# A change to a kernel

A Trainium2 kernel in Tile. Each change is traced through the code before it is run; then its result is given, and at the end why.

## The inputs

From the reference program:

~~~python
kernel_name = 'mk_adaln_d2_jaxref_r8_4f40ed'
~~~

The reference program's inputs, by name, type and shape:

~~~text
L0_attn_x: float32 [16, 512, 128]
L0_attn_w_attn: float32 [128, 384]
L0_attn_w_proj: float32 [128, 128]
L0_ffn_W_r: float32 [128, 128]
L0_ffn_W_k: float32 [128, 128]
L0_ffn_W_v: float32 [128, 128]
L0_ffn_mu_r: float32 [128]
L0_ffn_mu_k: float32 [128]
L0_c: float32 [16, 128]
L0_wmod: float32 [128, 768]
L1_attn_Wq: float32 [128, 128]
L1_attn_Wk: float32 [128, 128]
L1_attn_Wv: float32 [128, 128]
L1_attn_Wg: float32 [128, 128]
L1_attn_Wo: float32 [128, 128]
L1_attn_gn_w: float32 [128]
L1_attn_gn_b: float32 [128]
L1_ffn_Wqkv: float32 [384, 128]
L1_ffn_bqkv: float32 [384]
L1_ffn_Wo: float32 [128, 128]
L1_ffn_bo: float32 [128]
L1_ffn_g1: float32 [128]
L1_ffn_be1: float32 [128]
L1_ffn_g2: float32 [128]
L1_ffn_be2: float32 [128]
L1_ffn_Wg: float32 [8, 128]
L1_ffn_W1: float32 [8, 128, 512]
L1_ffn_b1: float32 [8, 512]
L1_ffn_W2: float32 [8, 512, 128]
L1_ffn_b2: float32 [8, 128]
L1_c: float32 [16, 128]
L1_wmod: float32 [128, 768]
~~~

## The kernel

This version passes the check below. Parts that the changes do not touch are left out, as marked.

~~~python
import math
from contextlib import ExitStack
import numpy as np
import concourse.bass as bass
import concourse.tile as tile
from concourse import mybir
from concourse._compat import with_exitstack
from concourse.masks import make_identity
F32 = mybir.dt.float32
BF16 = mybir.dt.bfloat16
U32, I32 = mybir.dt.uint32, mybir.dt.int32
AF = mybir.ActivationFunctionType
ALU = mybir.AluOpType
AX = mybir.AxisListType
P = 128
B, T, C = 16, 512, 128
NH, HD = 16, 8
MH, MD = 4, 32
NE, DF = 8, 512
NFC = DF // P
NBLK = 16
CH = 32
NCH = T // CH
NG = T // P
NC = P // CH
HV = HD + 1
RG, RH = 4, 4
# ... lines 28 to 33 stand in the diff
LN_EPS = 1e-5
# ... lines 35 to 51 stand in the diff
B_C1, B_WMOD1, B_Q, B_K, B_V, B_G, B_O, B_QKV, B_O2, B_GATE, B_END = np.cumsum(
# ... lines 53 to 62 stand in the diff
    c = np.zeros((P, K_END), f32)
    r = np.arange(P)
    c[:, K_BLK : K_BLK + P] = r[:, None] // HD == r[None, :] // HD
    c[:, K_OWN : K_OWN + RH * HV] = r[:, None] % RH == np.arange(RH * HV)[None, :] // HV
    c[:, K_HEAD : K_HEAD + RH] = r[:, None] % RH == np.arange(RH)[None, :]
    c[:, K_CAUSAL : K_CAUSAL + CH] = r[:, None] % CH <= np.arange(CH)[None, :]
    c[:, K_RANK : K_RANK + NE] = NE - np.arange(NE, dtype=f32)
    same = r[:, None] % DUO // B == r[None, :] % DUO // B
    c[:, K_MASK : K_MASK + P] = np.where(same, f32(0.0), f32(NEG))
    time = np.arange(T).reshape(NC, NG, CH).transpose(1, 0, 2).ravel()
    inv_freq = f32(1.0) / f32(10000.0) ** (np.arange(0, HD, 2, dtype=f32) / f32(HD))
    freqs = inv_freq[r % (RH * HD) // RH % (HD // 2)][:, None] * time.astype(f32)[None, :]
    head = r // (RH * HD) * RH + r % RH
    gamma = 1.0 - 2.0 ** (-5.0 - head.astype(np.float64))
    decay = gamma[:, None] ** (time.astype(np.float64) - T // 2)[None, :]
    for a, by in enumerate((decay * HD**-0.5, 1.0 / decay)):
        c[:, K_COS + a * T : K_COS + (a + 1) * T] = np.cos(freqs) * by
# ... lines 80 to 92 stand in the diff
def queued(chains, apart, width):
    chains, whole, running, begin, free = iter(chains), [], [], 0.0, 0.0
    until = dict.fromkeys("PVAG", 0.0)
    while True:
        while len(whole) < width and (steps := next(chains, None)) is not None:
            chain = Chain(steps, max(begin, free))
            whole.append(chain)
            running.append(chain)
            begin = chain.ready + apart
        if not running:
            return
        first = min(running, key=lambda chain: chain.ready)
        took = next(first.steps, None)
        if took is None:
            running.remove(first)
            if first.of is None:
# ... lines 109 to 118 stand in the diff
            running.remove(first)
            running += [Chain(steps, first.ready, first) for steps in took]
            continue
        for stage in took.split(";"):
            ends = [first.ready]
            for part in stage.split("|"):
                engine, us = part.lstrip("+")[0], float(part.lstrip("+")[1:])
                end = max(first.ready, until.get(engine, 0.0)) + us
                if engine in until:
                    until[engine] = end
# ... lines 129 to 145 stand in the diff
    mm = nc.tensor.matmul
    tt, ts = nc.vector.tensor_tensor, nc.vector.tensor_scalar
# ... lines 148 to 154 stand in the diff
    vec_sb = cp.tile([P, NVEC], F32, name="vec_sb")
    con = cp.tile([P, K_END], F32, name="con")
    wb_sb = cp.tile([P, B_END], F32, name="wb_sb")
    nc.scalar.dma_start(out=wa_sb, in_=wa)
    nc.scalar.dma_start(out=con, in_=const)
    nc.scalar.dma_start(out=vec_sb, in_=vec)
    nc.scalar.dma_start(out=wb_sb, in_=wb)
    blocks = ExitStack()
    wk = blocks.enter_context(tc.tile_pool(name="work", bufs=1))
    rp = blocks.enter_context(tc.tile_pool(name="rec", bufs=1))
    p1 = blocks.enter_context(tc.tile_pool(name="ps1", bufs=1, space=bass.MemoryType.PSUM))
    def bank_at(n):
        return p1.tile([P, T], F32, tag=f"bank{n}", name="bank")
    turn = [0]
# ... lines 169 to 171 left out
    def own(b, shape, tag, bufs=1):
        return wk.tile(shape, F32, tag=f"{tag}{b % WIDTH}", name=tag, bufs=bufs)
    def of_set(a, shape, tag):
        return wk.tile(shape, F32, tag=f"{tag}_{a}", name=tag, bufs=1)
    def work(tag, b, bufs=1):
        return own(b, [P, T], tag, bufs)
    free_values, free_sets, free_scores = list(range(NVAL)), list(range(NATT)), [0]
    free_banks = list(range(NBANK))
    def taken(free):
        while not free:
            yield "D0.5"
        return free.pop(0)
    held = {}
    def banks(n):
        while len(free_banks) < n:
            yield "D0.5"
        got = []
        for _ in range(n):
            at = free_banks.pop(0)
            t = bank_at(at)
            held[id(t)] = (at, t)
            got.append(t)
        return got
    def bank():
        (t,) = yield from banks(1)
        return t
    def back(*tiles):
        for t in tiles:
            free_banks.append(held.pop(id(t))[0])
# ... lines 201 to 204 left out
    X = {b: loaded(b) for b in range(WIDTH)}
    def wcol(sb, at, n=C):
        return sb[:, at : at + n]
    def v(i):
        return vec_sb[:, i : i + 1]
    def groups(t):
        return t.rearrange("p (g m) -> p g m", m=P)
    ident = cp.tile([P, P], F32, name="ident")
# ... lines 213 to 217 left out
    lneps = cp.tile([P, 1], F32, name="lneps")
    nc.gpsimd.memset(lneps, LN_EPS)
    eps4 = cp.tile([P, NG], F32, name="eps4")
    nc.gpsimd.memset(eps4, LN_EPS)
    power = cp.tile([P, NG], F32, name="power")
# ... lines 223 to 231 left out
    for n in range(NVAL):
# ... lines 233 to 241 left out
        v_rows.append(dp.tile([CH, NCH, NH * HV], F32, name=f"v_rows{n}"))
# ... lines 243 to 266 left out
    def modulation(sb, at_c, at_w, name):
# ... lines 268 to 271 left out
        ps = next_bank()
# ... lines 273 to 284 left out
        for i in (2, 5):
# ... lines 286 to 289 left out
            size = cp.tile([P, B], F32, name=f"{name}_a{i}")
            stt(size, g, -1.0, g, ALU.mult, ALU.max)
            stt(g, size, 0.25, sign, ALU.max, ALU.mult)
        return m
    mod0 = modulation(wa_sb, A_C0, A_WMOD0, "mod0")
    mod1 = modulation(wb_sb, B_C1, B_WMOD1, "mod1")
    gbe2 = cp.tile([P, B], F32, name="gbe2")
    ts(gbe2, mod1[:, 5, :], v(V_BE2), None, ALU.mult)
# ... lines 298 to 304 stand in the diff
        for n, m in enumerate(some):
            nc.tensor.transpose(ps[0:B, n * C : (n + 1) * C], m, ident)
        nc.vector.tensor_copy(
# ... lines 308 to 313 stand in the diff
    ts(wend[:, 2], wcol(wb_sb, B_O), 0.5, None, ALU.mult)
    def apart(group, inst):
        tc.declare_no_dep(inst, group=group, reason="rows of different tokens")
        tc.add_to_no_dep_group(group, inst)
    def normed(b, xn):
        st = own(b, [P, NG, 6], "st")
        mv = own(b, [P, NG, 2], "mv")
        for g in range(NG):
# ... lines 322 to 325 left out
        rs = own(b, [P, NG], "rs")
# ... lines 327 to 339 left out
    def turned(xn, b, m, i, dst, parts):
        ps = yield from bank()
        for g in range(NG):
            nc.tensor.transpose(parts(ps)[:, g], xn[:, g, :], ident)
        yield "P0.9"
        nc.scalar.activation(
            dst, ps, AF.Identity, bias=m[:, i, b : b + 1], scale=m[:, i + 1, b : b + 1]
        )
        back(ps)
        yield "A0.8"
    def norm(b, m, i, dst, parts):
# ... lines 351 to 370 stand in the diff
        return ch % NG * NC + ch // NG
    def by_token(ps, src, w):
        for g in range(NG):
            mm(
                groups(ps)[:, g, :],
                lhsT=groups(src)[:, g, :],
# ... lines 377 to 380 left out
    def spread_values(b, h, wv, a):
        vt, vh, vc, vr = values[a], v_heads[a], v_chunks[a], v_rows[a]
        v_ps = yield from bank()
# ... lines 384 to 390 left out
        rows = vt.rearrange("p g n k -> p g (n k)")
# ... lines 392 to 394 left out
        for c in range(NC):
            at = slice(c * CH, (c + 1) * CH)
# ... lines 397 to 403 left out
    def masked(a, k):
        t = of_set(a, [P, NCH, RH, CH], "kh")
        for n in range(RH):
            nc.scalar.activation(
# ... lines 408 to 410 left out
                scale=con[:, K_HEAD + n : K_HEAD + n + 1],
            )
        return t
    def attended(b, own_values, q, k):
        vh, vc = v_heads[own_values], v_chunks[own_values]
        own_set = yield from taken(free_sets)
        state, o_ps = states[own_set], []
# ... lines 418 to 581 left out
        o_ps, halves = yield from attended(b, own_values, *qk)
# ... lines 583 to 613 left out
        mm(k_ps, lhsT=wcol(wa_sb, A_K), rhs=xk, start=True, stop=True)
# ... lines 615 to 617 left out
        nc.scalar.activation(th, r_ps, AF.Tanh, scale=0.5)
# ... lines 619 to 662 left out
        nc.scalar.activation(gate, g_ps, AF.Tanh, scale=0.5)
# ... lines 664 to 667 left out
        o_ps, halves = yield from attended(b, own_values, *qk)
# ... lines 669 to 694 left out
    def router_weights():
# ... lines 696 to 720 left out
        for at, n, rhs in ((0, C, ident), (C, NE, wgc[:, 0, :])):
# ... lines 722 to 731 left out
        back(wo_ps, bo_ps)
        yield "V0.5"
    def both_layers(b):
        w = yield from linear_attention(b)
        yield from channel_mix(b, w)
        yield from retention(b, w)
        res, xn = work("ex", b), groups(work("q", b))
# ... lines 739 to 784 stand in the diff
        k_own.append(t)
# ... lines 786 to 791 stand in the diff
        return [t[:, 0 : 2 * CE].rearrange("p (g k) -> p g k", k=CE) for t in ps]
    def attention(i):
# ... lines 794 to 810 stand in the diff
        q = work("q")
        nc.scalar.activation(q, qk_ps[0], AF.Identity, bias=v(V_BQ))
        ko, ao = k_own[i % 2], att_own[i % 2]
        for n in range(MH):
            rows = slice(n * MD, (n + 1) * MD)
            src = duos(qk_ps[1])[rows]
            if n % 2:
                ts(ko[rows, :, n], src, vec_sb[rows, V_BK : V_BK + 1], None, ALU.add)
            else:
# ... lines 820 to 826 stand in the diff
                lhsT=groups(h)[:, g],
                rhs=w_end[:, 1],
                start=True,
                stop=True,
            )
        yield "P1.2|A2.1|V1.5"
# ... lines 833 to 842 stand in the diff
                mm(
                    s_ps[d * DUO : (d + 1) * DUO, g * P : (g + 1) * P],
                    lhsT=q[:, t0 : t0 + DUO],
                    rhs=ko[:, g * ND + d].rearrange("p n m -> p (n m)"),
                    start=True,
                    stop=True,
                )
        yield "A0.9|P1.9"
        sc = work("sc")
        stt(
            groups(sc),
            groups(s_ps),
            1.0 / math.sqrt(MD),
            mask.unsqueeze(1).to_broadcast([P, 4, P]),
# ... lines 857 to 863 stand in the diff
            duos(sc), duos(sc), top.unsqueeze(2).to_broadcast([P, MH * 4, DUO]), ALU.subtract
        )
# ... lines 866 to 872 stand in the diff
        nc.gpsimd.tensor_tensor(
            duos(sc), duos(sc), tot.unsqueeze(2).to_broadcast([P, MH * 4, DUO]), ALU.mult
        )
        yield "G1.1"
        att = work("att")
        nc.vector.transpose(att, sc)
        yield "V0.7"
        for d in range(ND):
# ... lines 881 to 887 stand in the diff
                    ot_ps[n * MD : (n + 1) * MD, g * P : (g + 1) * P],
                    lhsT=vt[:, g, n * MD : (n + 1) * MD],
                    rhs=ao[:, g * MH + n].rearrange("p d m -> p (d m)"),
                    start=True,
                    stop=True,
                )
# ... lines 894 to 901 stand in the diff
                lhsT=groups(o)[:, g],
                rhs=w_end[:, 0],
                start=True,
                stop=True,
            )
        yield "P1.2"
# ... lines 908 to 931 stand in the diff
            nc.vector.bn_stats(st[:, g, :], r[:, g, 0:C])
        for g in range(4):
            nc.vector.bn_aggr(mv[:, g, :], st[:, g, :])
        yield "V1.8"
        rs = small([P, 4], "r_rs")
        nc.gpsimd.tensor_tensor(rs, mv[:, :, 1], eps4, ALU.add)
        nc.gpsimd.tensor_tensor(rs, rs, power, ALU.pow)
        yield "G1.3"
# ... lines 940 to 955 stand in the diff
            r[:, :, C:],
            rs.unsqueeze(2).to_broadcast([P, 4, NE]),
            ALU.mult,
        )
        nc.vector.tensor_tensor(
            eq, eq, wgc[:, 1, :].unsqueeze(1).to_broadcast([P, 4, NE]), ALU.add
        )
        top = small([P, 4], "top4")
        nc.vector.tensor_reduce(top, eq, AX.X, ALU.max)
        yield "A1.6|V0.6"
        nc.vector.tensor_tensor(
            eq, eq, top.unsqueeze(2).to_broadcast([P, 4, NE]), ALU.is_equal
        )
        nc.vector.tensor_tensor(
            eq, eq, wcol(con, K_RANK, NE).unsqueeze(1).to_broadcast([P, 4, NE]), ALU.mult
        )
        first, hot = small([P, 4], "first"), small([P, 4, NE], "hot", BF16)
        nc.vector.tensor_reduce(first, eq, AX.X, ALU.max)
        yield "V0.6"
# ... lines 975 to 982 stand in the diff
        yield "P0.3"
# ... lines 984 to 990 stand in the diff
            cnt.rearrange("p e g -> p (e g)"),
            0.0,
            ALU.mult,
# ... lines 994 to 999 stand in the diff
            pos,
            pos_ps[:, 0 : 4 * NE].rearrange("p (g e) -> p g e", e=NE),
# ... lines 1002 to 1191 stand in the diff
                a_ps[:, a * P : (a + 1) * P],
                AF.Identity,
# ... lines 1194 to 1214 stand in the diff
    a = {name: np.asarray(value) for name, value in inputs.items()}
    def packed(*columns):
        return np.ascontiguousarray(np.concatenate(columns, axis=1))
    natural = np.arange(C).reshape(RG, RH, HD)
    by_i = natural.transpose(0, 2, 1).ravel()
# ... lines 1220 to 1243 left out
    vec = packed(
        *(
            a[name].reshape(-1, C).T
            for name in (
                "L0_ffn_mu_r",
                "L0_ffn_mu_k",
                "L1_attn_gn_w",
                "L1_attn_gn_b",
                "L1_ffn_bqkv",
                "L1_ffn_bo",
                "L1_ffn_g1",
# ... lines 1255 to 1270 stand in the diff
    )
    arrays = {
        "x": np.ascontiguousarray(a["L0_attn_x"]),
        "wa": wa,
        "wb": wb,
        "vec": vec,
        "wex": experts,
# ... lines 1278 to 1280 left out
    args = [
        nc.dram_tensor(
# ... lines 1283 to 1286 left out
    args.append(nc.dram_tensor("out_x", (B, T, C), F32, kind="ExternalOutput").ap())
# ... lines 1288 to 1293 left out
~~~

## The check

Each version is built for the chip and then run in the instruction-level simulator with its race detector on. The run must end, and the outputs must be finite and agree with the reference within bounds. A version can fail by a data race, a semaphore race, a deadlock, NaN or inf, wrong values, a read of memory that it has not written, or a refusal by the build. The simulator fills memory that was never written with NaN and refuses most reads of bytes that still belong to an earlier tile. Tile gives a tile its slot at its first write; tiles of one tag take their slots in the order in which the code first writes them, while other ready work may be reordered; a deadlock over slots is found when the kernel is built.

## Change 1, to the kernel above

~~~diff
--- before.py
+++ after.py
@@ -28,6 +28,7 @@
 GRP = 8
 DUO = 2 * B
 WIDTH = 4
+NTILE = 4
 NBANK = 6
 NVAL, NATT = 3, 2
 ND = P // DUO
@@ -35,17 +36,19 @@
 DEN_EPS = 1e-6
 NEG = -1e30
 TS = 2 * P
-NFULL = B * T // TS
-NSLOT = NFULL + NE - 1
-REGION = B * T
-R_X, R_G, R_RES, R_END = np.cumsum([0, C, C, C]).tolist()
-E_W1, E_W2, E_NB1, E_OUT, E_END = np.cumsum([0, DF, DF, NFC, 1]).tolist()
-NONE = 1e6
+REGION = B * T + TS
+SPARE = NE * REGION
+FIRST, PICKS = 5, 2
+NPAIR = (B * T // TS) - PICKS * (NBLK - FIRST + 1)
+NSLOT = NPAIR + NE - 1
+NPART = NPAIR * 2
+R_X, R_ID, R_G, R_RES, R_END = np.cumsum([0, C, 1, C, C]).tolist()
+E_W1, E_W2, E_B1, E_B2, E_END = np.cumsum([0, DF, DF, NFC, 1]).tolist()
+NONE = 1 << 20
 V_MUR, V_MUK, V_GNW, V_GNB, V_BQ, V_BK, V_BV, V_BO, V_G1, V_BE1, V_G2, V_BE2 = range(12)
-V_B2 = 12
-V_B1 = V_B2 + NE
-NVEC = V_B1 + NE * NFC
+NVEC = 12
 NMOD = 7
+NGATE = NMOD - 1
 A_C0, A_WMOD0, A_ATTN, A_PROJ, A_R, A_K, A_V, A_END = np.cumsum(
     [0, B, 6 * C, 3 * C, C, C, C, C]
 ).tolist()
@@ -53,10 +56,10 @@
     [0, B, 6 * C, C, C, C, C, C, 3 * C, C, NE]
 ).tolist()
 (
-    K_BLK, K_OWN, K_HEAD, K_CAUSAL, K_RANK, K_MASK, K_COS, K_SIN, K_TRI, K_TOK, K_ROW, K_FILL, K_REG,
-    K_EXP, K_END,
+    K_BLK, K_OWN, K_HEAD, K_CAUSAL, K_RANK, K_MASK, K_COS, K_SIN, K_TRI, K_TOK, K_SLOT, K_FILL, K_REG,
+    K_NEXT, K_TIE, K_EXP, K_END,
 ) = np.cumsum(
-    [0, P, RH * HV, RH, CH, NE, P, 2 * T, 2 * T, P, 8 * NBLK, 1, T * B // P, 2 * NE, 2 * NE]
+    [0, P, RH * HV, RH, CH, NE, P, 2 * T, 2 * T, P, 4 * NBLK, NSLOT, NPART, NE, 2 * NE, 2 * NE, 2 * NE]
 ).tolist()
 def constants():
     f32 = np.float32
@@ -80,13 +83,17 @@
         c[:, K_SIN + a * T : K_SIN + (a + 1) * T] = np.sin(freqs) * by
     c[:, K_TRI : K_TRI + P] = r[:, None] < r[None, :]
     group = np.arange(4 * NBLK)
-    c[:, K_TOK : K_TOK + 8 * NBLK : 2] = (r % B * T + r // B)[:, None] + GRP * group[None, :]
-    c[:, K_TOK + 1 : K_TOK + 8 * NBLK : 2] = r[:, None] + P * group[None, :]
-    c[:, K_ROW] = r
-    c[:, K_FILL : K_FILL + T * B // P] = P * np.arange(T * B // P)
-    c[:, K_REG : K_REG + 2 * NE] = REGION * (np.arange(2 * NE) % NE)
-    c[:, K_EXP : K_EXP + 2 * NE] = np.arange(2 * NE) % NE
+    c[:, K_TOK : K_TOK + 4 * NBLK] = (r % B * T + r // B)[:, None] + GRP * group[None, :]
+    c[:, K_SLOT : K_SLOT + NSLOT] = np.arange(NSLOT)
+    c[:, K_FILL : K_FILL + NPART] = P * np.arange(NPART)
+    place = np.arange(2 * NE)
+    c[:, K_REG : K_REG + NE] = REGION * np.arange(NE)
+    c[:, K_NEXT : K_NEXT + 2 * NE] = REGION * (place % NE) + TS * (place // NE)
+    c[:, K_TIE : K_TIE + 2 * NE] = place / (2 * NE)
+    c[:, K_EXP : K_EXP + 2 * NE] = place % NE
     return c
+class Begun(list):
+    pass
 class Chain:
     def __init__(self, steps, ready, of=None):
         self.steps, self.ready, self.of, self.parts = steps, ready, of, 0
@@ -109,10 +116,18 @@
                 assert first is whole.pop(0), "a chain's buffers are those of the one that ends first"
                 free = first.ready
                 continue
+            if first.of is first:
+                continue
             first.of.parts -= 1
             first.of.ready = max(first.of.ready, first.ready)
             if first.of.parts == 0:
                 running.append(first.of)
+            continue
+        if isinstance(took, Begun):
+            for steps in took:
+                chain = Chain(steps, first.ready)
+                chain.of = chain
+                running.append(chain)
             continue
         if not isinstance(took, str):
             first.parts = len(took)
@@ -129,17 +144,6 @@
                 if part[0] != "+":
                     ends.append(end)
             first.ready = max(ends) + 0.1
-def staggered(chains, apart):
-    chains, running, step = iter(chains), [], 0
-    while True:
-        if step % apart == 0 and (chain := next(chains, None)) is not None:
-            running.append(chain)
-        if not running:
-            return
-        for chain in list(running):
-            if next(chain, chain) is chain:
-                running.remove(chain)
-        step += 1
 @with_exitstack
 def tile_adaln(ctx: ExitStack, tc: tile.TileContext, x, wa, wb, vec, wex, const, out):
     nc = tc.nc
@@ -148,7 +152,8 @@
     stt = nc.vector.scalar_tensor_tensor
     cp = ctx.enter_context(tc.tile_pool(name="const", bufs=1))
     dp = ctx.enter_context(tc.tile_pool(name="dram", bufs=1, space=bass.MemoryType.DRAM))
-    token_rows = dp.tile([B * T, R_END], F32, name="token_rows")
+    res_rows = dp.tile([B * T, C], F32, name="res_rows")
+    sorted_rows = dp.tile([SPARE + TS, R_END], F32, name="sorted_rows")
     h_rows = dp.tile([B * T, C], F32, name="h_rows")
     mod_rows = dp.tile([B, NMOD * C], F32, name="mod_rows")
     wa_sb = cp.tile([P, A_END], F32, name="wa_sb")
@@ -298,7 +303,7 @@
     gg2 = cp.tile([P, B], F32, name="gg2")
     ts(gg2, mod1[:, 5, :], v(V_G2), None, ALU.mult)
     mod_sb = own(WIDTH - 1, [P, NMOD, C], "gated")[0:B]
-    of_entry = (mod0[:, 2], mod0[:, 5], mod1[:, 2], gbe2, gg2, mod1[:, 4], mod1[:, 3])
+    of_entry = (mod0[:, 2], mod0[:, 5], mod1[:, 2], gbe2, mod1[:, 4], mod1[:, 3], gg2)
     for n0 in (0, 4):
         ps = next_bank()
         some = of_entry[n0 : n0 + 4]
@@ -308,6 +313,9 @@
             mod_sb[:, n0 : n0 + len(some)].rearrange("s n c -> s (n c)"), ps[0:B, 0 : len(some) * C]
         )
     nc.sync.dma_start(out=mod_rows, in_=mod_sb.rearrange("s n c -> s (n c)"))
+    gain = cp.tile([P, C], F32, name="gain")
+    for n in range(GRP):
+        nc.sync.dma_start(out=gain[n * B : (n + 1) * B], in_=mod_rows[:, NGATE * C :])
     wend = cp.tile([P, 3, C], F32, name="wend")
     nc.vector.tensor_copy(wend[:, 0], wcol(wa_sb, A_PROJ))
     ts(wend[:, 1], wcol(wa_sb, A_V), 0.5, None, ALU.mult)
@@ -351,20 +359,16 @@
         xn = groups(work("q", b))
         yield from normed(b, xn)
         yield from turned(xn, b, m, i, dst, parts)
-    by_time = token_rows.rearrange("(g p s) k -> s p g k", s=B, p=P)
+    by_time = res_rows.rearrange("(g p s) k -> s p g k", s=B, p=P)
     def gated_weights(b):
         w = own(b, [P, NMOD, C], "gated")
         nc.sync.dma_start(
-            out=w.rearrange("p n c -> p (n c)"),
-            in_=mod_rows[b : b + 1, :].to_broadcast([P, NMOD * C]),
+            out=w[:, 0:NGATE].rearrange("p n c -> p (n c)"),
+            in_=mod_rows[b : b + 1, 0 : NGATE * C].to_broadcast([P, NGATE * C]),
         )
         return w
     def closing_weights(b, w):
         nc.gpsimd.tensor_tensor(w[:, 0:3], w[:, 0:3], wend, ALU.mult)
-        nc.sync.dma_start(
-            out=by_time[b, :, :, R_G:R_RES],
-            in_=w[:, 4:5].to_broadcast([P, NG, C]),
-        )
     def spread(t):
         return t.rearrange("p (g c s) -> p c g s", g=NG, c=NC)
     def at_chunk(ch):
@@ -739,46 +743,42 @@
         nc.gpsimd.tensor_tensor(
             groups(res), X[b], w[:, 3].unsqueeze(1).to_broadcast([P, NG, C]), ALU.add
         )
-        nc.sync.dma_start(out=by_time[b, :, :, R_RES:R_END], in_=groups(res))
+        nc.sync.dma_start(out=by_time[b], in_=groups(res))
         yield from normed(b, xn)
-        for n, op in ((5, ALU.mult), (6, ALU.add)):
+        for n, op in ((4, ALU.mult), (5, ALU.add)):
             nc.gpsimd.tensor_tensor(xn, xn, w[:, n : n + 1].to_broadcast([P, NG, C]), op)
         nc.sync.dma_start(out=h_rows.rearrange("(g p s) c -> s p g c", s=B, p=P)[b], in_=xn)
         if b == WIDTH:
             yield from router_weights()
     queued((both_layers(b) for b in range(B)), 10.0, WIDTH)
     blocks.close()
-    psum = ExitStack()
-    wk = psum.enter_context(tc.tile_pool(name="work2", bufs=2))
-    p1 = psum.enter_context(tc.tile_pool(name="ps1b", bufs=7, space=bass.MemoryType.PSUM))
-    def bank(b=0):
-        return p1.tile([P, T], F32, tag="bank", name="bank")
+    wk = ctx.enter_context(tc.tile_pool(name="work2", bufs=2))
+    tp = ctx.enter_context(tc.tile_pool(name="tiles", bufs=1))
+    p1 = ctx.enter_context(tc.tile_pool(name="ps1b", bufs=1, space=bass.MemoryType.PSUM))
+    free_banks[:] = range(8)
+    free_tiles = list(range(NTILE))
     def work(tag, bufs=2):
         return wk.tile([P, T], F32, tag=tag, name=tag, bufs=bufs)
-    def work2(tag, bufs=2):
-        return wk.tile([P, 2, T], F32, tag=tag, name=tag, bufs=bufs)
-    ep = ctx.enter_context(tc.tile_pool(name="experts", bufs=1, side="right"))
-    order = dp.tile([NE * REGION, 2], F32, name="order")
-    none = ep.tile([P, NE * REGION // P * 2], F32, name="none")
-    nc.gpsimd.memset(none, NONE)
-    nc.scalar.dma_start(out=order.rearrange("(p n) a -> p (n a)", p=P), in_=none)
-    by_group = token_rows.rearrange("(g p) k -> p g k", p=P)
+    def small(shape, tag, dtype=F32, bufs=2):
+        return wk.tile(shape, dtype, tag=tag, name=tag, bufs=bufs)
+    def table(shape, name, dtype=F32):
+        return wk.tile(shape, dtype, name=name, bufs=1)
+    by_group = res_rows.rearrange("(g p) k -> p g k", p=P)
     h_group = h_rows.rearrange("(g p) c -> p g c", p=P)
-    ex = ep.tile([P, NE, E_END], F32, name="ex")
-    nc.vector.tensor_scalar(
-        ex[:, :, E_NB1 : E_OUT],
-        vec_sb[:, V_B1 : V_B1 + NE * NFC].rearrange("p (e f) -> p e f", f=NFC),
-        -1.0,
-        None,
-        ALU.mult,
-    )
-    cnt = ep.tile([P, NE, 5], F32, name="cnt")
+    out_rows = out.rearrange("b t c -> (b t) c")
+    cnt = table([P, NE, 5], "cnt")
     nc.vector.tensor_copy(cnt[:, :, 0], wcol(con, K_REG, NE))
-    keep5 = ep.tile([P, NE, 5], F32, name="keep5")
+    keep5 = table([P, NE, 5], "keep5")
     nc.gpsimd.memset(keep5, 1.0)
     nc.gpsimd.memset(keep5[:, :, 0:1], 0.0)
-    few_ps = p1.tile([P, 2, 2 * P], F32, tag="few", name="few_ps", bufs=1)
-    k_own, att_own = [], []
+    blank = table([P, 2, R_G], "blank")
+    nc.gpsimd.memset(blank, 0.0)
+    nc.vector.memset(blank[:, :, R_ID:R_G].bitcast(U32), NONE)
+    blank_rows = lambda at: sorted_rows[at, 0:R_G].rearrange("(p a) k -> p a k", a=2)
+    nc.sync.dma_start(out=blank_rows(slice(SPARE, SPARE + TS)), in_=blank)
+    next_row = table([1, 2, NE], "next_row")
+    nc.vector.tensor_copy(next_row.rearrange("p a e -> p (a e)"), con[0:1, K_NEXT : K_NEXT + 2 * NE])
+    k_own, att_own, rows_of = [], [], []
     for n in range(2):
         t = wk.tile([P, 4 * ND, MH, DUO], F32, name=f"k_own{n}", bufs=1)
         nc.gpsimd.memset(t, 0.0)
@@ -786,6 +786,10 @@
         t = wk.tile([P, 4 * MH, ND, DUO], F32, name=f"att_own{n}", bufs=1)
         nc.vector.memset(t, 0.0)
         att_own.append(t)
+    for n in range(3):
+        t = wk.tile([P, 4, R_END], F32, name=f"rows{n}", bufs=1)
+        nc.gpsimd.tensor_copy(t[:, :, R_G:R_RES], gain.unsqueeze(1).to_broadcast([P, 4, C]))
+        rows_of.append(t)
     def duos(t):
         return t.rearrange("p (n m) -> p n m", m=DUO)
     def halves(ps):
@@ -794,17 +798,18 @@
         res = wk.tile([P, 4, CE], F32, tag="res", name="res", bufs=7)
         nc.sync.dma_start(out=res[:, :, 0:C], in_=h_group[:, 4 * i : 4 * i + 4])
         yield "D3.0"
-        h_ps = bank()
+        h_ps = yield from bank()
         for g in range(4):
             nc.tensor.transpose(groups(h_ps)[:, g, :], res[:, g, 0:C], ident)
         yield "P0.7"
         h = work("hb", 3)
         nc.scalar.copy(h, h_ps)
+        back(h_ps)
         nc.gpsimd.tensor_tensor(
             res[:, :, 0:C], res[:, :, 0:C], b_end[:, 0:C].unsqueeze(1).to_broadcast([P, 4, C]), ALU.add
         )
         yield "A0.6|+G1.1"
-        qk_ps = [bank(), bank()]
+        qk_ps = yield from banks(2)
         for a in range(2):
             mm(qk_ps[a], lhsT=wcol(wb_sb, B_QKV + a * C), rhs=h, start=True, stop=True)
         yield "P1.9"
@@ -820,7 +825,8 @@
                 nc.scalar.activation(
                     ko[rows, :, n], src, AF.Identity, bias=vec_sb[rows, V_BK : V_BK + 1]
                 )
-        v_ps = [bank(), bank()]
+        back(*qk_ps)
+        v_ps = yield from banks(2)
         for g in range(4):
             mm(
                 halves(v_ps)[g // 2][:, g % 2],
@@ -833,10 +839,11 @@
         vt = wk.tile([P, 4, CE], F32, tag="vt", name="vt", bufs=3)
         for a, t in enumerate(halves(v_ps)):
             nc.scalar.copy(vt[:, 2 * a : 2 * a + 2], t)
+        back(*v_ps)
         nc.gpsimd.tensor_tensor(
             res[:, :, C:], vt[:, :, C:], b_end[:, C:].unsqueeze(1).to_broadcast([P, 4, NE]), ALU.add
         )
-        s_ps = bank()
+        s_ps = yield from bank()
         for g in range(4):
             for d in range(ND):
                 t0 = g * P + d * DUO
@@ -857,7 +864,8 @@
             ALU.mult,
             ALU.add,
         )
-        top = wk.tile([P, MH * 4], F32, tag="top", name="top")
+        back(s_ps)
+        top = small([P, MH * 4], "top")
         nc.vector.tensor_reduce(top, duos(sc), AX.X, ALU.max)
         yield "V1.4"
         nc.gpsimd.tensor_tensor(
@@ -866,7 +874,7 @@
         yield "G1.1"
         nc.scalar.activation(sc, sc, AF.Exp)
         yield "A0.7"
-        tot = wk.tile([P, MH * 4], F32, tag="tot", name="tot")
+        tot = small([P, MH * 4], "tot")
         nc.vector.tensor_reduce(tot, duos(sc), AX.X, ALU.add)
         nc.vector.reciprocal(tot, tot)
         yield "V1.0"
@@ -881,7 +889,7 @@
             rows = slice(d * DUO, (d + 1) * DUO)
             nc.scalar.copy(ao[rows, :, d], duos(att)[rows])
         yield "A2.6"
-        ot_ps = bank()
+        ot_ps = yield from bank()
         for g in range(4):
             for n in range(MH):
                 mm(
@@ -894,8 +902,9 @@
         yield "P1.7"
         o = work("o")
         nc.scalar.activation(o, ot_ps, AF.Identity, bias=v(V_BV))
+        back(ot_ps)
         yield "A0.7"
-        pr_ps = [bank(), bank()]
+        pr_ps = yield from banks(2)
         for g in range(4):
             mm(
                 halves(pr_ps)[g // 2][:, g % 2],
@@ -908,24 +917,13 @@
         for a, t in enumerate(halves(pr_ps)):
             both = slice(2 * a, 2 * a + 2)
             tt(res[:, both], t, res[:, both], ALU.add)
+        back(*pr_ps)
         yield "V0.9"
         return res
-    def small(shape, tag, dtype=F32):
-        return wk.tile(shape, dtype, tag=tag, name=tag)
-    def stats(pool, src, n, tag):
-        st = pool.tile([P, n, 6], F32, tag=tag + "_st", name="st", bufs=3)
-        mv = pool.tile([P, n, 2], F32, tag=tag + "_mv", name="mv", bufs=3)
-        for g in range(n):
-            nc.vector.bn_stats(st[:, g, :], src[:, g * C : (g + 1) * C])
-        for g in range(n):
-            nc.vector.bn_aggr(mv[:, g, :], st[:, g, :])
-        yield
-        rs = pool.tile([P, n], F32, tag=tag + "_rs", name="rs", bufs=3)
-        nc.scalar.activation(rs, mv[:, :, 1], AF.Sqrt, bias=lneps)
-        yield
-        nc.vector.reciprocal(rs, rs)
-        return mv, rs
+    counted, scattered, chosen = [], [], []
     def route(i, r):
+        row = rows_of[i % 3]
+        nc.sync.dma_start(out=row[:, :, R_RES:R_END], in_=by_group[:, 4 * i : 4 * i + 4])
         st = small([P, 4, 6], "r_st")
         mv = small([P, 4, 2], "r_mv")
         for g in range(4):
@@ -940,16 +938,14 @@
         off = small([P, 4], "r_off")
         stt(off, mv[:, :, 0], -1.0, rs, ALU.mult, ALU.mult)
         yield "V0.2"
-        row = work("row")
         for g in range(4):
             nc.scalar.activation(
-                groups(row)[:, g],
+                row[:, g, R_X:R_ID],
                 r[:, g, 0:C],
                 AF.Identity,
                 bias=off[:, g : g + 1],
                 scale=rs[:, g : g + 1],
             )
-        nc.sync.dma_start(out=by_group[:, 4 * i : 4 * i + 4, R_X:R_G], in_=groups(row))
         eq = small([P, 4, NE], "eq")
         nc.vector.tensor_tensor(
             eq,
@@ -975,8 +971,9 @@
         nc.vector.tensor_tensor(
             hot, eq, first.unsqueeze(2).to_broadcast([P, 4, NE]), ALU.is_equal
         )
-        yield "V0.3"
-        pos_ps = few_ps[:, i % 2]
+        nc.vector.tensor_copy(row[:, :, R_ID].bitcast(U32), con[:, K_TOK + 4 * i : K_TOK + 4 * i + 4])
+        yield "V0.4"
+        pos_ps = yield from bank()
         hot_f = hot.rearrange("p g e -> p (g e)")
         mm(pos_ps[:, 0 : 4 * NE], lhsT=tri, rhs=hot_f, start=True, stop=True)
         mm(pos_ps[:, 4 * NE : 8 * NE], lhsT=ones, rhs=hot_f, start=True, stop=True)
@@ -984,7 +981,7 @@
         nc.vector.tensor_copy(
             cnt[:, :, 1:5], pos_ps[:, 4 * NE : 8 * NE].rearrange("p (g e) -> p e g", e=NE)
         )
-        cum = small([P, NE, 5], "cum")
+        cum = small([P, NE, 5], "cum", bufs=4)
         nc.vector.tensor_tensor_scan(
             cum.rearrange("p e g -> p (e g)"),
             keep5.rearrange("p e g -> p (e g)"),
@@ -994,6 +991,7 @@
             ALU.add,
         )
         nc.vector.tensor_copy(cnt[:, :, 0], cum[:, :, 4])
+        counted.append(i)
         yield "V0.9"
         pos = small([P, 4, NE], "pos")
         nc.vector.tensor_tensor(
@@ -1002,190 +1000,185 @@
             cum[:, :, 0:4].rearrange("p e g -> p g e"),
             ALU.add,
         )
+        back(pos_ps)
         nc.vector.tensor_tensor(pos, pos, hot, ALU.mult)
         to = small([P, 4], "to")
         nc.vector.tensor_reduce(to, pos, AX.X, ALU.add)
-        idx = wk.tile([P, 4], U32, tag="idx", name="idx", bufs=8)
+        idx = small([P, 4], "idx", U32, bufs=4)
         nc.vector.tensor_copy(idx, to)
         yield "V0.7"
         for g in range(4):
             put = nc.gpsimd.indirect_dma_start(
-                out=order,
+                out=sorted_rows,
                 out_offset=bass.IndirectOffsetOnAxis(ap=idx[:, g : g + 1], axis=0),
-                in_=con[:, K_TOK + 2 * (4 * i + g) : K_TOK + 2 * (4 * i + g + 1)],
+                in_=row[:, g],
                 in_offset=None,
             )
-            apart("order", put.ins)
+            apart("rows", put.ins)
             yield "G1.2"
-    def attend_and_route(i):
-        if i == 4:
-            nc.sync.dma_start(out=ex[:, :, 0 : E_NB1], in_=wex)
-        r = yield from attention(i)
-        yield from route(i, r)
-    queued((attend_and_route(i) for i in range(NBLK)), 9.0, 7)
-    psum.close()
-    tp = ctx.enter_context(tc.tile_pool(name="tiles", bufs=1))
-    sp = ctx.enter_context(tc.tile_pool(name="ps", bufs=2, space=bass.MemoryType.PSUM))
-    def table(shape, name, dtype=F32):
-        return ep.tile(shape, dtype, name=name)
-    eo = sp.tile([P, NE], F32, tag="eo", name="eo", bufs=1)
-    for e in range(NE):
+        scattered.append(i)
+        return cum[:, :, 4]
+    def whole_tiles(upto):
+        key = small([1, 2, NE], "key")
+        tt(key, upto[0:1].unsqueeze(1).to_broadcast([1, 2, NE]), next_row, ALU.subtract)
+        key_f = key.rearrange("p a e -> p (a e)")
+        tt(key_f, key_f, con[0:1, K_TIE : K_TIE + 2 * NE], ALU.subtract)
+        best = small([1, 8], "best")
+        nc.vector.max(out=best, in_=key_f)
+        pick = small([1, PICKS, 2 * NE], "pick")
+        tt(
+            pick,
+            key_f.unsqueeze(1).to_broadcast([1, PICKS, 2 * NE]),
+            best[:, 0:PICKS].unsqueeze(2).to_broadcast([1, PICKS, 2 * NE]),
+            ALU.is_equal,
+        )
+        both = small([1, 2, PICKS, 2 * NE], "both")
+        for n, by in enumerate((next_row.rearrange("p a e -> p (a e)"), con[0:1, K_EXP : K_EXP + 2 * NE])):
+            tt(both[:, n], pick, by.unsqueeze(1).to_broadcast([1, PICKS, 2 * NE]), ALU.mult)
+        sums = small([1, 2 * PICKS], "sums")
+        nc.vector.tensor_reduce(sums, both.rearrange("p n j k -> p (n j) k"), AX.X, ALU.add)
+        picked = small([1, 2, PICKS], "picked", I32, bufs=4)
+        nc.vector.tensor_copy(picked.rearrange("p n j -> p (n j)"), sums)
+        used = small([1, NE], "used")
+        nc.vector.tensor_reduce(used, pick.rearrange("p j (a e) -> p e j a", e=NE), AX.XY, ALU.add)
+        stt(
+            next_row,
+            used.unsqueeze(1).to_broadcast([1, 2, NE]),
+            float(TS),
+            next_row,
+            ALU.mult,
+            ALU.add,
+        )
+        return picked
+    def slots(upto):
+        at = next_row[:, 0]
+        left = table([1, NE], "left")
+        tt(left, upto[0:1], at, ALU.subtract)
+        fill = table([1, NE, NPART], "fill")
+        tt(
+            fill,
+            left.unsqueeze(2).to_broadcast([1, NE, NPART]),
+            con[0:1, K_FILL : K_FILL + NPART].unsqueeze(1).to_broadcast([1, NE, NPART]),
+            ALU.is_gt,
+        )
+        pairs = table([1, 2, NE], "pairs")
+        nc.vector.tensor_reduce(pairs, fill.rearrange("p e (j a) -> p a e j", a=2), AX.X, ALU.add)
+        halves_of = table([1, 2, NE], "halves_of")
+        ts(halves_of[:, 0], pairs[:, 1], 2.0, None, ALU.mult)
+        tt(halves_of[:, 1], pairs[:, 0], pairs[:, 1], ALU.subtract)
+        upto_part = table([1, 2 * NE], "upto_part")
+        one16 = table([1, 2 * NE], "one16")
+        nc.vector.memset(one16, 1.0)
+        flat = halves_of.rearrange("p a e -> p (a e)")
+        nc.vector.tensor_tensor_scan(upto_part, one16, flat, 0.0, ALU.mult, ALU.add)
+        start = table([1, 2 * NE], "start")
+        tt(start, upto_part, flat, ALU.subtract)
+        base = table([1, 2, NE], "base")
+        for a in range(2):
+            stt(base[:, a], start[:, a * NE : (a + 1) * NE], -float(P), at, ALU.mult, ALU.add)
+        stt(base[:, 1], halves_of[:, 0], float(P), base[:, 1], ALU.mult, ALU.add)
+        slot_n = con[0:1, K_SLOT : K_SLOT + NSLOT]
+        unit = table([1, NSLOT], "unit")
+        most = table([1, 1], "most")
+        ts(most, upto_part[:, NE - 1 : NE], 0.5, float(NPAIR), ALU.mult, ALU.min)
+        stt(unit, slot_n, most, slot_n, ALU.min, ALU.add)
+        def all_slots(t):
+            return t.unsqueeze(1).to_broadcast([1, NSLOT, 2 * NE])
+        units = unit.unsqueeze(2).to_broadcast([1, NSLOT, 2 * NE])
+        ind, tmp = table([1, NSLOT, 2 * NE], "ind"), table([1, 2, NSLOT, 2 * NE], "tmp")
+        tt(ind, all_slots(start), units, ALU.is_le)
+        tt(tmp[:, 0], all_slots(upto_part), units, ALU.is_gt)
+        tt(ind, ind, tmp[:, 0], ALU.mult)
+        stt(tmp[:, 0], units, float(P), all_slots(base.rearrange("p a e -> p (a e)")), ALU.mult, ALU.add)
+        ts(tmp[:, 0], tmp[:, 0], -float(SPARE), None, ALU.add)
+        tt(tmp[:, 0], tmp[:, 0], ind, ALU.mult)
+        tt(tmp[:, 1], all_slots(con[0:1, K_EXP : K_EXP + 2 * NE]), ind, ALU.mult)
+        sums = table([1, 2, NSLOT], "slot_sums")
+        nc.vector.tensor_reduce(
+            sums.rearrange("p n s -> p (n s)"), tmp.rearrange("p n s k -> p (n s) k"), AX.X, ALU.add
+        )
+        ts(sums[:, 0], sums[:, 0], float(SPARE), None, ALU.add)
+        picked = table([1, 2, NSLOT], "slot_picked", I32)
+        nc.vector.tensor_copy(picked, sums)
+        return picked
+    def expert_tile(picked, at, parts):
+        n = parts * P
+        yield from taken(free_tiles)
+        row = nc.sync.value_load(picked[0:1, 0, at : at + 1], min_val=0, max_val=SPARE)
+        e = nc.sync.value_load(picked[0:1, 1, at : at + 1], min_val=0, max_val=NE - 1)
+        w = tp.tile([P, E_END], F32, tag="w", name="w", bufs=NTILE)
+        nc.sync.dma_start(out=w, in_=wex[bass.ds(e, 1)].rearrange("a p k -> p (a k)"))
+        x_in = tp.tile([P, 2, R_END], F32, tag="x_in", name="x_in", bufs=NTILE)
+        got = nc.sync.dma_start(
+            out=x_in[:, 0:parts],
+            in_=sorted_rows[bass.ds(row, n)].rearrange("(p a) k -> p a k", a=parts),
+        )
+        tc.add_to_no_dep_group("rows", got.ins)
+        yield "D4.0"
+        x_ps = yield from bank()
+        for a in range(parts):
+            nc.tensor.transpose(x_ps[:, a * P : (a + 1) * P], x_in[:, a, R_X:R_ID], ident)
+        yield "P0.4"
+        y = tp.tile([P, TS], F32, tag="y", name="y", bufs=NTILE)[:, 0:n]
+        nc.scalar.activation(y, x_ps[:, 0:n], AF.Identity, bias=v(V_BE1), scale=v(V_G1))
+        back(x_ps)
+        yield "A0.6"
+        hid = []
+        h_ps = yield from banks(2)
+        for d in range(2):
+            for f in range(2 * d, 2 * d + 2):
+                mm(
+                    h_ps[d][:, f % 2 * n : (f % 2 + 1) * n],
+                    lhsT=w[:, E_W1 + f * P : E_W1 + (f + 1) * P],
+                    rhs=y,
+                    start=True,
+                    stop=True,
+                )
+            yield "P1.0"
+        for f in range(NFC):
+            d, part = f // 2, slice(f % 2 * n, (f % 2 + 1) * n)
+            if f % 2 == 0:
+                hid.append(tp.tile([P, 2 * TS], F32, tag=f"hid{d}", name="hid", bufs=2))
+            b1 = w[:, E_B1 + f : E_B1 + f + 1]
+            if d:
+                nc.scalar.activation(hid[d][:, part], h_ps[d][:, part], AF.Relu, bias=b1)
+            else:
+                ts(hid[d][:, part], h_ps[d][:, part], b1, 0.0, ALU.add, ALU.max)
+        back(*h_ps)
+        yield "V0.7|A0.8"
+        o_ps = yield from bank()
         for f in range(NFC):
             mm(
-                eo[:, e : e + 1],
-                lhsT=ex[:, e, E_W2 + f * C : E_W2 + (f + 1) * C],
-                rhs=v(V_B1 + e * NFC + f),
+                o_ps[:, 0:n],
+                lhsT=w[:, E_W2 + f * C : E_W2 + (f + 1) * C],
+                rhs=hid[f // 2][:, f % 2 * n : (f % 2 + 1) * n],
                 start=f == 0,
                 stop=f == NFC - 1,
             )
-    for e in range(NE):
-        nc.scalar.activation(
-            ex[:, e, E_OUT:E_END],
-            eo[:, e : e + 1],
-            AF.Identity,
-            bias=vec_sb[:, V_B2 + e : V_B2 + e + 1],
-        )
-    count = table([P, NE], "count")
-    tt(count, cnt[:, :, 0], wcol(con, K_REG, NE), ALU.subtract)
-    nfill = T * B // P
-    fill = table([P, NE, nfill], "fill")
-    tt(
-        fill,
-        count.unsqueeze(2).to_broadcast([P, NE, nfill]),
-        wcol(con, K_FILL, nfill).unsqueeze(1).to_broadcast([P, NE, nfill]),
-        ALU.is_gt,
-    )
-    pairs = table([P, 2, NE], "pairs")
-    nc.vector.tensor_reduce(
-        pairs, fill.rearrange("p e (j a) -> p a e j", a=2), AX.X, ALU.add
-    )
-    halves_of = table([P, 2, NE], "halves_of")
-    ts(halves_of[:, 0], pairs[:, 1], 2.0, None, ALU.mult)
-    tt(halves_of[:, 1], pairs[:, 0], pairs[:, 1], ALU.subtract)
-    upto = table([P, 2 * NE], "upto")
-    one16 = table([P, 2 * NE], "one16")
-    nc.gpsimd.memset(one16, 1.0)
-    flat = halves_of.rearrange("p a e -> p (a e)")
-    nc.vector.tensor_tensor_scan(upto, one16, flat, 0.0, ALU.mult, ALU.add)
-    start = table([P, 2 * NE], "start")
-    tt(start, upto, flat, ALU.subtract)
-    slot_n = con[:, K_ROW : K_ROW + 1]
-    unit = table([P, 1], "unit")
-    ts(unit, upto[:, NE - 1 : NE], 0.5, float(NFULL), ALU.mult, ALU.min)
-    stt(unit, unit, slot_n, slot_n, ALU.min, ALU.add)
-    ind = table([P, 2 * NE], "ind")
-    ts(ind, start, unit, None, ALU.is_le)
-    tmp = table([P, 2 * NE], "tmp")
-    ts(tmp, upto, unit, None, ALU.is_gt)
-    tt(ind, ind, tmp, ALU.mult)
-    of_slot = table([P, 3], "of_slot")
-    base = table([P, 2 * NE], "base")
-    stt(base, wcol(con, K_REG, 2 * NE), 1.0 / P, start, ALU.mult, ALU.subtract)
-    tt(base[:, NE:], base[:, NE:], halves_of[:, 0], ALU.add)
-    ts(base, base, unit, None, ALU.add)
-    tt(tmp, ind, base, ALU.mult)
-    nc.vector.tensor_reduce(of_slot[:, 1:2], tmp, AX.X, ALU.add)
-    line = table([P, 2], "line", U32)
-    nc.vector.tensor_copy(line[:, 0:1], of_slot[:, 1:2])
-    ts(line[:, 1:2], of_slot[:, 1:2], 1.0, None, ALU.add)
-    listed = table([P, 2, 2 * P], "listed")
-    in_slot = (NSLOT, NFULL)
-    for a in range(2):
-        nc.gpsimd.indirect_dma_start(
-            out=listed[0 : in_slot[a], a],
-            out_offset=None,
-            in_=order.rearrange("(r n) a -> r (n a)", n=P),
-            in_offset=bass.IndirectOffsetOnAxis(ap=line[0 : in_slot[a], a : a + 1], axis=0),
-        )
-    tmp = table([P, 2 * NE], "tmp2")
-    tt(tmp, ind, wcol(con, K_EXP, 2 * NE), ALU.mult)
-    nc.vector.tensor_reduce(of_slot[:, 0:1], tmp, AX.X, ALU.add)
-    nc.vector.tensor_reduce(of_slot[:, 2:3], ind, AX.X, ALU.add)
-    unused = table([P, 1], "unused")
-    ts(unused, of_slot[:, 2:3], -NONE, NONE, ALU.mult, ALU.add)
-    turn_ps = sp.tile([P, 2, 2, TS], F32, tag="turn", name="turn_ps", bufs=1)
-    out_ps = sp.tile([P, 2, TS], F32, tag="out", name="out_ps", bufs=1)
-    put = table([P, 2, NSLOT], "put", U32)
-    take = table([P, 2, NSLOT], "take", U32)
-    for a in range(2):
-        n = in_slot[a]
-        ts(listed[0:n, a], listed[0:n, a], unused[0:n], None, ALU.max)
-        list_ps = turn_ps[:, a].rearrange("p b n -> p (b n)")[:, 0 : 2 * NSLOT]
-        for k in range(2):
-            nc.tensor.transpose(
-                list_ps[:, k * NSLOT : k * NSLOT + n],
-                listed[0:n, a].rearrange("p (m k) -> p k m", k=2)[:, k],
-                ident[0:n, 0:n],
-            )
-        ts(take[:, a, 0:n], list_ps[:, NSLOT : NSLOT + n], float(B * T - 1), None, ALU.min)
-        nc.vector.tensor_copy(put[:, a, 0:n], list_ps[:, 0:n])
-    e_ps = turn_ps[0:1, 0, 1, 0:P]
-    nc.tensor.transpose(e_ps, of_slot[:, 0:1], ident)
-    expert_i = table([1, P], "expert_i", I32)
-    nc.vector.tensor_copy(expert_i, e_ps)
-    out_rows = out.rearrange("b t c -> (b t) c")
-    def expert_tile(s):
-        parts = 2 if s < NFULL else 1
-        n = parts * P
-        x_in = tp.tile([P, 2, R_END], F32, tag="x_in", name="x_in", bufs=6)
-        for a in range(parts):
-            nc.gpsimd.indirect_dma_start(
-                out=x_in[:, a],
-                out_offset=None,
-                in_=token_rows,
-                in_offset=bass.IndirectOffsetOnAxis(ap=take[:, a, s : s + 1], axis=0),
-            )
-        yield
-        e = nc.scalar.value_load(expert_i[0:1, s : s + 1], min_val=0, max_val=NE - 1)
-        w = tp.tile([P, E_END], F32, tag="w", name="w", bufs=4)
-        nc.scalar.copy(w, ex[:, bass.ds(e, 1), :].rearrange("p a k -> p (a k)"))
-        yield
-        x_ps = turn_ps[:, 0, s % 2, 0:n]
-        for a in range(parts):
-            nc.tensor.transpose(x_ps[:, a * P : (a + 1) * P], x_in[:, a, R_X:R_G], ident)
-        yield
-        y = tp.tile([P, TS], F32, tag="y", name="y", bufs=4)[:, 0:n]
-        nc.scalar.activation(y, x_ps, AF.Identity, bias=v(V_BE1), scale=v(V_G1))
-        yield
-        h_ps = [sp.tile([P, 2, TS], F32, tag=f"h_ps{d}", name="h_ps")[:, :, 0:n] for d in range(2)]
-        for f in range(NFC):
-            mm(
-                h_ps[f // 2][:, f % 2],
-                lhsT=w[:, E_W1 + f * P : E_W1 + (f + 1) * P],
-                rhs=y,
-                start=True,
-                stop=True,
-            )
-        yield
-        hid = []
-        for d in range(2):
-            t = tp.tile([P, 2, TS], F32, tag=f"hid{d}", name="hid", bufs=3)[:, :, 0:n]
-            less = w[:, E_NB1 + 2 * d : E_NB1 + 2 * d + 2].unsqueeze(2).to_broadcast([P, 2, n])
-            tt(t, h_ps[d], less, ALU.max)
-            hid.append(t)
-        yield
-        o_ps = out_ps[:, s % 2, 0:n]
-        for f in range(NFC):
-            mm(
-                o_ps,
-                lhsT=w[:, E_W2 + f * C : E_W2 + (f + 1) * C],
-                rhs=hid[f // 2][:, f % 2],
-                start=f == 0,
-                stop=f == NFC - 1,
-            )
-        yield
-        acc = tp.tile([P, TS], F32, tag="acc", name="acc", bufs=3)[:, 0:n]
-        stt(acc, o_ps, w[:, E_OUT:E_END], y, ALU.add, ALU.add)
-        yield
-        a_ps = turn_ps[:, 1, s % 2, 0:n]
+        yield "P1.9"
+        acc = tp.tile([P, TS], F32, tag="acc", name="acc", bufs=2)[:, 0:n]
+        stt(acc, o_ps[:, 0:n], w[:, E_B2:E_END], y, ALU.add, ALU.add)
+        back(o_ps)
+        yield "V0.5"
+        a_ps = yield from bank()
         for a in range(parts):
             nc.tensor.transpose(a_ps[:, a * P : (a + 1) * P], acc[:, a * P : (a + 1) * P], ident)
-        yield
-        mv, rs = yield from stats(tp, a_ps, parts, "last")
-        off = tp.tile([P, 2], F32, tag="off", name="off", bufs=3)[:, 0:parts]
-        stt(off, mv[:, :, 0], -1.0, rs, ALU.mult, ALU.mult)
-        yield
-        z = tp.tile([P, 2, C], F32, tag="z", name="z", bufs=4)[:, 0:parts]
+        yield "P0.4"
+        st = tp.tile([P, 2, 6], F32, tag="l_st", name="l_st", bufs=3)
+        mv = tp.tile([P, 2, 2], F32, tag="l_mv", name="l_mv", bufs=3)
+        for a in range(parts):
+            nc.vector.bn_stats(st[:, a, :], a_ps[:, a * C : (a + 1) * C])
+        for a in range(parts):
+            nc.vector.bn_aggr(mv[:, a, :], st[:, a, :])
+        yield "V0.9"
+        rs = tp.tile([P, 2], F32, tag="l_rs", name="l_rs", bufs=3)[:, 0:parts]
+        nc.gpsimd.tensor_tensor(rs, mv[:, 0:parts, 1], eps4[:, 0:parts], ALU.add)
+        nc.gpsimd.tensor_tensor(rs, rs, power[:, 0:parts], ALU.pow)
+        yield "G1.3"
+        off = tp.tile([P, 2], F32, tag="l_off", name="l_off", bufs=3)[:, 0:parts]
+        stt(off, mv[:, 0:parts, 0], -1.0, rs, ALU.mult, ALU.mult)
+        yield "V0.2"
+        z = tp.tile([P, 2, C], F32, tag="z", name="z", bufs=NTILE)[:, 0:parts]
         for a in range(parts):
             nc.scalar.activation(
                 z[:, a],
@@ -1194,21 +1187,49 @@
                 bias=off[:, a : a + 1],
                 scale=rs[:, a : a + 1],
             )
-        yield
+        back(a_ps)
+        yield "A0.8"
         tt(z, z, x_in[:, 0:parts, R_G:R_RES], ALU.mult)
         tt(z, z, x_in[:, 0:parts, R_RES:R_END], ALU.add)
-        yield
+        yield "V0.9"
         for a in range(parts):
             sent = nc.gpsimd.indirect_dma_start(
                 out=out_rows,
-                out_offset=bass.IndirectOffsetOnAxis(ap=put[:, a, s : s + 1], axis=0),
+                out_offset=bass.IndirectOffsetOnAxis(
+                    ap=x_in[:, a, R_ID:R_G].bitcast(U32), axis=0
+                ),
                 in_=z[:, a],
                 in_offset=None,
                 bounds_check=B * T - 1,
                 oob_is_err=False,
             )
             apart("out", sent.ins)
-    staggered((expert_tile(s) for s in range(NSLOT)), 3)
+        free_tiles.append(0)
+        yield "G2.2"
+    def last_tiles(upto):
+        ends = table([1, NE], "ends", I32)
+        nc.vector.tensor_copy(ends, upto[0:1])
+        for e in range(NE):
+            end = nc.sync.value_load(ends[0:1, e : e + 1], min_val=0, max_val=SPARE - TS)
+            put = nc.sync.dma_start(out=blank_rows(bass.ds(end, TS)), in_=blank)
+            apart("rows", put.ins)
+        picked = slots(upto)
+        yield "V4.0"
+        yield Begun(expert_tile(picked, s, 2 if s < NPAIR else 1) for s in range(NSLOT))
+    def attend_and_route(i):
+        r = yield from attention(i)
+        upto = yield from route(i, r)
+        n = counted.index(i) + 1
+        while len(chosen) < n - 1 or not set(counted[:n]) <= set(scattered):
+            yield "D0.5"
+        chosen.append(i)
+        if n >= FIRST:
+            picked = whole_tiles(upto)
+            yield "V1.0"
+            yield Begun(expert_tile(picked, at, 2) for at in range(PICKS))
+        if n == NBLK:
+            yield from last_tiles(upto)
+    queued((attend_and_route(i) for i in range(NBLK)), 14.0, 7)
 def kernel(**inputs):
     import concourse.bacc as bacc
     from concourse.bass_utils import run_bass_kernel_spmd
@@ -1255,16 +1276,16 @@
                 "L1_ffn_be1",
                 "L1_ffn_g2",
                 "L1_ffn_be2",
-                "L1_ffn_b2",
-                "L1_ffn_b1",
             )
         )
     )
     experts = np.ascontiguousarray(
         np.concatenate(
             [
-                a["L1_ffn_W1"].transpose(1, 0, 2),
-                a["L1_ffn_W2"].reshape(NE, NFC, P, C).transpose(2, 0, 1, 3).reshape(P, NE, DF),
+                a["L1_ffn_W1"],
+                a["L1_ffn_W2"].reshape(NE, NFC, P, C).transpose(0, 2, 1, 3).reshape(NE, P, DF),
+                a["L1_ffn_b1"].reshape(NE, NFC, P).transpose(0, 2, 1),
+                a["L1_ffn_b2"].reshape(NE, C, 1),
             ],
             axis=2,
         )
~~~

### Trace

1. Hunks in the diff's order.
- Constants: `NPAIR`, `NSLOT`, `NPART`, `REGION`, `SPARE`, row layout `R_*`, weight layout `E_*`, and the `K_*` tables.
- `queued`: `Begun` spawns chains whose `of` is themselves; `staggered` goes.
- DRAM: `token_rows` becomes `res_rows` and `sorted_rows` `[SPARE + TS, R_END]`.
- `of_entry` moves `gg2` to entry 6; `gain` is read back from `mod_rows`.
- Second phase: 8 banks through `banks`/`back`, `blank`, `next_row`, three `rows_of` tiles.
- `route` scatters whole rows into `sorted_rows`; `whole_tiles`, `slots`, `last_tiles` pick the tiles.
- `expert_tile` reads by register row, loads `w` from `wex`, scatters by the id column.
- The host repacks `experts` per expert.

2. Numbers. `R_X, R_ID, R_G, R_RES, R_END` = 0, 128, 129, 257, 385. `REGION` = 8192+256 = 8448; `SPARE` = 67584. `NPAIR` = 32 − 2·(16−5+1) = 8, `NSLOT` = 15, `NPART` = 16. `E_END` = 512+512+4+1 = 1029, and the host joins W1, W2, four columns of b1 and one of b2 in that order. The lengths listed for `K_*` match the writes: 64 for `K_TOK`, 15 for `K_SLOT`, 16 for `K_FILL`.

3. Moved gate entries. The norm loop uses `(4, mult), (5, add)`; `of_entry` now has `mod1[:, 4]`, `mod1[:, 3]` there, and `gg2` is read at `NGATE * C:`. Row order is `(g p s)` with s innermost, so partition p of a group has sequence p % 16. `gain[n * B : (n + 1) * B]` repeats the 16 rows eight times, which fits. `K_TOK` gives `r % B * T + r // B + 8·group`, the output row.

4. Can PSUM banks deadlock the Python generators? Each chain gives back what it holds before it asks again: `back(*qk_ps)` precedes `v_ps`, `back(*v_ps)` precedes `s_ps`, and in the expert `back(*h_ps)` precedes `o_ps`. No chain holds one bank while waiting for another. `expert_tile` holds a tile token while waiting for a bank, but bank holders never wait for tokens. Eight banks of 2 KiB fill PSUM, after `blocks.close()` freed the first pool.

5. Are two whole tiles always available? At n = 5, 2560 tokens are counted; each later step adds 512 and removes 512. With at most one full tile among eight experts the remainder is at most 7·255+511 = 2296, below 2560. So both picks hold at least 256 rows. The key of an expert's second tile is 256 lower than its first, so the first is taken no later. Tie fractions of 1/16 are exact in fp32 at this size. `nc.vector.max` finds 8 of 16 values. That the scatters are traced first is required by `set(counted[:n]) <= set(scattered)`.

6. Does a read see its rows? `got` only joins the group through `add_to_no_dep_group`; it declares no absence of dependency, so earlier scatters should still order before it, while later scatters skip it. Later scatters land at rows at or above the current count, and the picked rows are below it. The addresses are disjoint. How the race detector treats indirect rows is not printed; the scatters among themselves already relied on distinct rows.

7. Remainder slots. 2048 tokens remain. Halves number at most 16+7 = 23; with eight pairs taken, 8 + (23−16) = 15 slots suffice. For an unused slot `ind` is zero, so the row is `SPARE` and the expert 0. For slot 0, unit 0 and start 0 give `row = at`. For the last slot 14, unit = 14 + most, beyond `upto_part` where fewer halves exist, giving `SPARE`. The indices stay in bounds: `SPARE + TS` rows exist.

8. What do the padding rows hold? Writers of `sorted_rows`: the scatter `in_=row[:, g]`, all 385 columns, for real tokens only; and `blank_rows = lambda at: sorted_rows[at, 0:R_G]`, columns 0 to 128 only, at `SPARE` and at each expert's end. No line writes columns 129 to 384 of a padding row. The reader is
`in_=sorted_rows[bass.ds(row, n)].rearrange("(p a) k -> p a k", a=parts)`
which takes all 385 columns. An expert whose remainder is not a multiple of 128 makes its last slot read past its end, and any unused slot reads `SPARE` whole.

9. Are those columns used? The transpose takes only `R_X:R_ID`, zeros there, so the matmul path stays finite: y becomes the bias, and the variance gets `eps4`. Then `tt(z, z, x_in[:, 0:parts, R_G:R_RES], ALU.mult)` and the add of `R_RES:R_END` run on every partition, padding included. With the simulator's fill, those operands are NaN, so z has NaN in the padding rows. The scatter drops these rows: id `1 << 20` exceeds `B * T - 1` and `oob_is_err=False`. Hence the NaN does not reach `out`, but it does arise in a VectorE result on the way, which the check also counts. The removed code clipped `take` to `B * T - 1`, so its gather read only written rows.

10. Could every padding row happen to be written? The scatters write each region only from its base up to its count; rows past the end are above every scatter. `SPARE` rows get no scatter at all. Only remainders all multiples of 128 with all 15 slots used would avoid it, and 2048 tokens then give 16 halves, with at least four pairs among the eight experts, which fill at most 12 of the 15 slots. So it occurs on every input.

11. Other places. The id column: `row[:, :, R_ID].bitcast(U32)` is a converting copy of values up to 8191, then used as `x_in[:, a, R_ID:R_G].bitcast(U32)`; 4-byte elements, aligned. The `cum` tag has 4 buffers, and `upto` is read after about four 1.2 µs scatters with chains 14 µs apart, so a wait for a free buffer is unlikely. `hid` has two buffers per tag, written in code order. SBUF: the large additions are w 16.5 KB, x_in 12.3 KB and rows 18.5 KB, while `ex` (about 33 KB) leaves; no exact total can be formed.

12. Weighing. Index arithmetic, banks and layouts close. The unwritten 256 columns of padding rows are read and multiplied on every schedule; the first numerical sign is NaN in z. The remaining doubt is whether a NaN that is discarded by the bounds check is flagged; a flag on the DMA read itself would be named G instead. The forecast is a failure by NaN on the way.

Verdict before the run: it produces NaN or inf (chance of passing: 36 in 100).

### Result

The version produced NaN or inf.

~~~text
NonfiniteError: sorted_rows_61 has 12800 nan elements, 12.987012987012985%
~~~

## Trying a fix

Step 8 found this fault: a 256-row read of `sorted_rows` holds 256 · 385 = 98560 elements, and 12800 is 50 padding rows times the 256 columns `R_G:R_END`. That is 12.987%, refused already at the read, before `z`.

~~~diff
--- before.py
+++ after.py
@@ -772,8 +772,8 @@
     nc.gpsimd.memset(keep5, 1.0)
     nc.gpsimd.memset(keep5[:, :, 0:1], 0.0)
-    blank = table([P, 2, R_G], "blank")
+    blank = table([P, 2, R_END], "blank")
     nc.gpsimd.memset(blank, 0.0)
     nc.vector.memset(blank[:, :, R_ID:R_G].bitcast(U32), NONE)
-    blank_rows = lambda at: sorted_rows[at, 0:R_G].rearrange("(p a) k -> p a k", a=2)
+    blank_rows = lambda at: sorted_rows[at, :].rearrange("(p a) k -> p a k", a=2)
     nc.sync.dma_start(out=blank_rows(slice(SPARE, SPARE + TS)), in_=blank)
     next_row = table([1, 2, NE], "next_row")
~~~

The existing memset now zeroes all 385 columns of `blank`, apart from the id set after it, and both users of `blank_rows` write whole rows at each end and at `SPARE`. Even a two-part slot on a single half reaches at most 255 rows past an end, so 256 blank rows cover it. The cost is 2048 bytes more per partition. A race between register-addressed reads and later scatters may have been hidden, but the addresses are disjoint, so a pass is likelier. Chance of passing: 77 in 100.

The patched version passed the check.

The run confirms that whole blank rows remove the NaN from the load; the patched version was not run on a chip. The patch cures the unwritten read: every padding row that a slot loads is now stored in full first. It gives up 2048 bytes per partition and no overlap, and the blank stores grow from 129 to 385 columns. The wider `blank` and the wider `blank_rows` were tested only together. The printed code shows no other place to mend.

## Why change 1 failed

The rule, which the message and its count bear out: the simulator refuses a DMA load whose source holds NaN, even in elements whose results are later dropped. By the code a chip would not be harmed, and there the patch changes no value in `out`; what it mends is the read of unwritten memory, which the check refuses. The gain and residual columns enter only `z`, row by row, and a bounds check drops a blank row by its id. Before the change, clipping `take` to `float(B * T - 1)` kept the gather on written rows.

The trace in hindsight. Step 8 decided it, by setting the writers of `sorted_rows` column by column against the load.

Step 12 is false in "the first numerical sign is NaN in z": the message names `sorted_rows`, the source of the load, so `z` was not reached. Its "a flag on the DMA read itself would be named G instead" is false too: that read was flagged, as nonfinite. Step 9's account of NaN in `z` describes a stage that was not run.

The doubt whether discarded NaN is flagged is not settled by this run, since the NaN was refused at the load, before anything was discarded. Step 6 left indirect rows in the race detector open; the failure does not settle that, but the patched version leaves them as they were and passed.

To carry over. When a change starts loading whole padded rows from a DRAM buffer, check that the padding writer covers every column the load takes, even columns whose results a bounds check later drops.
